# A change to a kernel

A Trainium2 kernel in raw Bass. Each change is traced through the code before it is run; then its result is given, and at the end why.

## The inputs

From the reference program:

~~~python
kernel_name = 'mk_conv_seq_d4_conv_nhwc256_r4_2fbc25'
~~~

The reference program's inputs, by name, type and shape:

~~~text
x: float32 [8, 16, 16, 64]
L0_conv_wq: float32 [64, 8]
L0_conv_bq: float32 [8]
L0_conv_wk: float32 [64, 8]
L0_conv_bk: float32 [8]
L0_conv_wv: float32 [64, 64]
L0_conv_bv: float32 [64]
L1_conv_gn_scale: float32 [64]
L1_conv_gn_bias: float32 [64]
L1_conv_Wq: float32 [64, 64]
L1_conv_bq: float32 [64]
L1_conv_Wk: float32 [64, 64]
L1_conv_bk: float32 [64]
L1_conv_Wv: float32 [64, 64]
L1_conv_bv: float32 [64]
L1_conv_Wo: float32 [64, 64]
L1_conv_bo: float32 [64]
L2_conv_in_proj_w: float32 [192, 64]
L2_conv_in_proj_b: float32 [192]
L2_conv_out_w: float32 [64, 64]
L2_conv_out_b: float32 [64]
L2_conv_w1: float32 [256, 64]
L2_conv_b1: float32 [256]
L2_conv_w2: float32 [64, 256]
L2_conv_b2: float32 [64]
L2_conv_g1: float32 [64]
L2_conv_beta1: float32 [64]
L2_conv_g2: float32 [64]
L2_conv_beta2: float32 [64]
L3_conv_w1: float32 [1, 1, 64, 128]
L3_conv_b1: float32 [128]
L3_conv_g1: float32 [128]
L3_conv_be1: float32 [128]
L3_conv_m1: float32 [128]
L3_conv_v1: float32 [128]
L3_conv_w2: float32 [3, 3, 4, 128]
L3_conv_b2: float32 [128]
L3_conv_g2: float32 [128]
L3_conv_be2: float32 [128]
L3_conv_m2: float32 [128]
L3_conv_v2: float32 [128]
L3_conv_w3: float32 [1, 1, 128, 64]
L3_conv_b3: float32 [64]
~~~

## The kernel

This version passes the check below. Parts that the changes do not touch are left out, as marked.

~~~python
from contextlib import ExitStack
import concourse.bass as bass
from concourse import mybir
F32 = mybir.dt.float32
F32R = mybir.dt.float32r
ALU = mybir.AluOpType
ACT = mybir.ActivationFunctionType
AX = mybir.AxisListType
IMAGES, SIDE, CH = 8, 16, 64
TOK = SIDE * SIDE
PAIRS = IMAGES // 2
GROUPS = PAIRS // 2
BLK = TOK // 128
RC = CH // 8
HEADS, HD = 8, 8
DFF = 256
FH = DFF // 128
CM = 128
PAD = SIDE + 2
HEX_RUNS = [[(-1, 0), (0, 0), (1, 0)], [(0, -1), (0, 1)], [(1, -1), (-1, 1)]]
NB = sum(len(run) for run in HEX_RUNS)
EPS_GN, EPS_LN, EPS_BN = 1e-6, 1e-5, 1e-3
# ... lines 23 to 32 stand in the diff
COLS = COL["L2_conv_b1"] + FH
CHUNKS, CONV_BLOCKS, TAPS = 2 * GROUPS, CM // 32, 9
PACKS = {
    "p0": [("wqk0", 128), ("vcol", COLS)],
    "pv": [("wv0_bd", 128), ("ident", 128)],
    "p1": [("wq1_bd", 128), ("wk1_bd", 128), ("wv1T_bd", 128), ("wo1_bd", 128), ("pairavg", 128),
# ... lines 39 to 45 stand in the diff
def build(nc, t, out):
    ctx = ExitStack()
    with ctx:
# ... lines 49 to 52 left out
        quad = ctx.enter_context(nc.psum_tensor("quad", [128, 4, 512], F32))
        low = [ctx.enter_context(nc.psum_tensor(f"bank{i}", [128, 512], F32)) for i in range(4, 6)]
        duo = ctx.enter_context(nc.psum_tensor("duo", [128, 1024], F32))
        bank = [quad[:, i, :] for i in range(4)] + [b[:, :] for b in low] + [duo[:, 0:512], duo[:, 512:1024]]
        S_BANK = bank[0:4]
        T_BANK = bank[4]
        O_BANK = bank[5]
        W_BANK = bank[6:8]
        HEX_BANK = [bank[7], bank[6]]
        D_BANK = bank[4:6]
        head_cast = sb("head_cast", 128, 2 * PAIRS, 128)
        epsln = sb("epsln", 128, 1)
        minus_half = sb("minus_half", 128, 1 + CHUNKS)
# ... lines 66 to 68 left out
        table = {}
        for p, parts in PACKS.items():
            at = 0
            for name, n in parts:
                table[name] = packed[p][:, at:at + n]
                at += n
        vcol, ident, centre = table["vcol"], table["ident"], table["centre"]
        inT = table["inT_bd"].rearrange("p (k m) -> p k m", k=3)
        head_sum = table["head_sum"]
# ... lines 78 to 84 stand in the diff
        cb = sb("cb", 128, 3)
        qb8 = sb("qb8", 128, 1)
        bnv = sb("bnv", 128, 1 + CHUNKS)
        bnr = sb("bnr", 128, 1 + CHUNKS)
        bninv = sb("bninv", 128, 1 + CHUNKS)
        c1s = sb("c1s", 128, 2, CM)
        centre_g = sb("centre_g", 128, 128)
        x2 = sb("x2", 128, GROUPS, 512)
        b1f = sb("b1f", 128, FH)
        b3f = sb("b3f", 128, 1)
        bnsh1 = sb("bnsh1", 128, 1)
        ctaps = sb("ctaps", 128, TAPS, 32)
        bnsh = sb("bnsh", 128, 1 + CHUNKS)
# ... lines 98 to 100 left out
        v0 = sb("v0", 128, PAIRS * BLK, 128)
# ... lines 102 to 129 left out
        w1g = sb("w1g", 128, DFF)
# ... lines 131 to 147 left out
        tables_in = {p: sem(f"{p}_in") for p in PACKS}
# ... lines 149 to 153 left out
        pool_step = sem("pool_step")
# ... lines 155 to 160 left out
        k0_sb = sem("k0_sb")
        v0_ps, v0_sb = sem("v0_ps"), sem("v0_sb")
# ... lines 163 to 169 left out
        stats_sb, gstats_ps, gstats_sb = sem("stats_sb"), sem("gstats_ps"), sem("gstats_sb")
# ... lines 171 to 183 left out
        affine_w, affine_b = sem("affine_w"), sem("affine_b")
# ... lines 185 to 187 left out
        bn_ready, bnrow_ps, taps_ready = sem("bn_ready"), sem("bnrow_ps"), sem("taps_ready")
        c3_ps, fin_sb = sem("c3_ps"), sem("fin_sb")
        def col(name, k=0):
            r = COL[name] + k
            return vcol[:, r:r + 1]
# ... lines 193 to 202 left out
        def key_product(engine, j, r):
            k0, n = RUN_START[r], len(HEX_RUNS[r])
            return engine.tensor_tensor(
                products[j][:, k0:k0 + n, :].rearrange("p k (a b) -> p k a b", b=SIDE),
                rep(q2[:, j, :].rearrange("p (a b) -> p a b", b=SIDE), n),
# ... lines 208 to 215 stand in the diff
        CONV2_BANKS = [bank[7], bank[4], bank[0], bank[1]]
        EARLY_TAPS, FIRST_TAPS = 2, 3
# ... lines 218 to 224 stand in the diff
        RUN_START = [0, 3, 5]
        SEVENTH_ADDED = (0, 1, 2)
        QUARTERS, QTOK = 4, TOK // 4
        def quarter_rows(q):
            return slice(32 * q, 32 * q + 32)
# ... lines 230 to 235 left out
        def flat(ap):
            return ap.rearrange("p a b -> p (a b)")
# ... lines 238 to 244 left out
        def _(sp):
# ... lines 246 to 248 left out
            sp.dma_start(packed["p2"][:, :], t["p2"]).then_inc(tables_in["p2"], 16)
            for n, (b, columns) in enumerate(RESULTS):
# ... lines 251 to 254 left out
        def _(pool):
            g = nc.gpsimd
            g.memset(pads[:, :, :, :, :].rearrange("p a b c d -> p (a b c d)"), 0.0).then_inc(zeroed, 1)
            g.memset(flat(head_cast[:, :, :]), 0.0).then_inc(pool_step, 1)
            g.memset(minus_half[:, :], -0.5).then_inc(pool_step, 1)
            g.memset(epsln[:, :], EPS_LN).then_inc(pool_step, 1)
            g.memset(epsgn[:, :], 0.0).then_inc(pool_step, 1)
            pool.wait_ge(pool_step, 4)
# ... lines 263 to 267 left out
            pool.wait_ge(tables_in["p0"], 16)
            pool.wait_ge(zeros_ready, 1)
            borders = [(buf, k, h) for buf, k in ((k2, 1), (v2, 2)) for h in range(GROUPS)]
            for j in range(PAIRS):
                pool.wait_ge(gvar_ready, j + 1)
                g.tensor_tensor(grs[:, j:j + 1], gvar[:, j:j + 1], minus_half[:, 0:1], ALU.pow)\
                    .then_inc(grs_ready, 1)
# ... lines 275 to 282 stand in the diff
                total, terms = value_sums[j][:, :, half], products[j][:, :, half]
                ins = g.tensor_tensor(total, terms[:, 0:NB - 1:2, :], terms[:, 1:NB - 1:2, :], ALU.add)
                if j in SEVENTH_ADDED:
                    ins.then_inc(avsum_part, 1)
                    pool.wait_ge(avsum_part, m + 1)
                    ins = g.tensor_tensor(total[:, 2, :], total[:, 2, :], terms[:, NB - 1, :], ALU.add)
                ins.then_inc(avsum_sb, 1)
            pool.wait_ge(affine_w, 1)
            for gr in range(GROUPS):
                pool.wait_ge(xhat_sb, 3 + gr)
                g.tensor_scalar(x2[:, gr, :], xhat[:, 2 + gr, :], col("L2_conv_g2"), b3f[:, :], ALU.mult, ALU.add)\
                    .then_inc(x2_ready, 1)
        @block.scalar
        def _(act):
            s = nc.scalar
            for p in ("p0", "pv", "p1"):
                act.dma_start(packed[p][:, :], t[p]).then_inc(tables_in[p], 16)
            s.preload_act_table_set("natural_log_exp_and_others")
            act.wait_ge(tables_in["p0"], 16)
            s.activation(qb8[:, :], col("L1_conv_bq"), ACT.Copy, scale=CH ** -0.5).then_inc(qb8_ready, 1)
            def queries0(gr):
# ... lines 304 to 310 stand in the diff
                    act.wait_ge(norm_done, BLK * (n - 2))
                for b in range(BLK):
                    s.activation(prob[:, n % 3, b, :], S_BANK[n % 4][:, b * TOK:(b + 1) * TOK], ACT.Exp,
                                 bias=nmax[:, n, b:b + 1], accum_out=rsum[:, n, b:b + 1]).then_inc(exp_done, 1)
            def copy_probT(n):
                act.wait_ge(probT_ps, n + 1)
                if n >= 4:
                    act.wait_ge(pv_ps, n // 2 - 1)
                s.activation(flat(probT[:, n % 4, :, :]), T_BANK, ACT.Copy).then_inc(probT_sb, 1)
            def keys_queries1(j):
                if j == 0:
                    act.wait_ge(qb8_ready, 1)
                act.wait_ge(qkv1_ps, 3 * j + 1)
                s.activation(q1[:, j, :], W_BANK[0][:, 0:TOK], ACT.Identity, bias=qb8[:, :],
                             scale=CH ** -0.5).then_inc(q1_sb, 1)
                act.wait_ge(qkv1_ps, 3 * j + 2)
                s.activation(k1[:, j, :], W_BANK[1][:, 0:TOK], ACT.Identity, bias=col("L1_conv_bk"))\
                    .then_inc(k1_sb, 1)
            def values1(j):
                act.wait_ge(qkv1_ps, 3 * j + 3)
                s.activation(flat(v1[:, 2 * j:2 * j + 2, :]), W_BANK[0][:, 0:TOK], ACT.Copy).then_inc(v1_sb, 1)
            def keys_queries2(j):
                act.wait_ge(kv2_border, 4)
                act.wait_ge(qkv2_ps, projections2(j, 0))
                s.activation(q2[:, j, :], PROJ2[j][0][:, 0:TOK], ACT.Identity, bias=col("in_proj_b", 0))\
                    .then_inc(q2_sb, 1)
                act.wait_ge(qkv2_ps, projections2(j, 1))
                s.activation(k2[:, j, 1:1 + SIDE, 1:1 + SIDE],
                             PROJ2[j][1][:, 0:TOK].rearrange("p (a b) -> p a b", b=SIDE),
                             ACT.Identity, bias=col("in_proj_b", 1)).then_inc(k2_sb, 1)
            def values2(j):
                act.wait_ge(qkv2_ps, projections2(j, 2))
                s.activation(v2[:, j, 1:1 + SIDE, 1:1 + SIDE],
                             PROJ2[j][2][:, 0:TOK].rearrange("p (a b) -> p a b", b=SIDE),
                             ACT.Identity, bias=col("in_proj_b", 2)).then_inc(v2_sb, 1)
            def hex_exps(gr):
                act.wait_ge(hex_shift, gr + 1)
                s.activation(flat(sexp[:, gr, :, :]), flat(sexp[:, gr, :, :]), ACT.Exp,
                             scale=float(HD) ** -0.5).then_inc(hex_exp, 1)
            def prepared2():
                act.wait_ge(prep2_ps, 1)
                s.activation(outc[:, :], PREP2_BANK[:, 0:128], ACT.Copy)
                s.activation(flat(w2c[:, :, :]), PREP2_BANK[:, 128:256], ACT.Copy)
                s.activation(cb[:, 0:2], PREP2_BANK[:, 256:258], ACT.Copy).then_inc(prep2_sb, 1)
# ... lines 355 to 377 stand in the diff
            hex_exps(0)
            values2(3)
# ... lines 380 to 389 left out
            def inverse_std(n):
                act.wait_ge(var_ps, n + 1)
                s.activation(lnv[:, n % 2, :], bank[6], ACT.Ln, bias=epsln[:, :]).then_inc(lnv_sb, 1)
# ... lines 393 to 396 left out
            def relu_ff(gr, h):
# ... lines 398 to 400 left out
                s.activation(hidden[gr][:, h, 0, :], bank[h], ACT.Relu, bias=b1f[:, h:h + 1]).then_inc(ff_act, 1)
            def conv1_out(gr):
# ... lines 403 to 407 left out
                s.activation(middle(c), image_rows(bank[c]), ACT.Relu, bias=bnsh1[:, :]).then_inc(c1_act, 1)
            def conv2_out(gr):
                act.wait_ge(c2_ps, gr + 1)
                c = 2 * gr
                for h in range(2):
                    dst, src = halves_of(c, h)
                    s.activation(dst, src, ACT.Relu, bias=bnsh[:, 1 + c:2 + c]).then_inc(c2_act, 1)
# ... lines 415 to 432 left out
        def _(dve):
            v = nc.vector
            step = [0]
            def done(ins):
                step[0] += 1
                ins.then_inc(dve_step, 1)
                dve.wait_ge(dve_step, step[0])
            v.memset(zeros[:, :], 0.0).then_inc(zeros_ready, 1)
            dve.wait_ge(tables_in["p0"], 16)
            def keys0(gr):
                dve.wait_ge(qk0_ps, gr + 1)
                v.tensor_scalar(k0[:, gr, :], L0_BANKS[1][:, 0:TOK], col("L0_conv_bk"), 0.0, ALU.add, ALU.max)\
# ... lines 445 to 453 stand in the diff
                                AX.X, ALU.max, negate=True).then_inc(max_ready, 1)
            def normalise(n):
                dve.wait_ge(exp_done, BLK * (n + 1))
                done(v.reciprocal(rrec[:, n, :], rsum[:, n, :]))
                if n >= 2:
                    dve.wait_ge(probT_ps, n - 1)
                for b in range(BLK):
                    v.tensor_scalar(probn[:, n % 2, b, :], prob[:, n % 3, b, :], rrec[:, n, b:b + 1], None,
                                    ALU.mult).then_inc(norm_done, 1)
            def residual(p):
                j = p % PAIRS
                dve.wait_ge(pv_ps, p + 1)
                bias, src, dst = (col("L0_conv_bv"), xT, yT) if p < PAIRS else (cb[:, 2:3], yT, zT)
                v.scalar_tensor_tensor(out=dst[:, j, :], in0=OUT_BANK[p][:, 0:TOK], scalar=bias, in1=src[:, j, :],
                                       op0=ALU.add, op1=ALU.add).then_inc(attn_out, 1)
            def stats(j):
                dve.wait_ge(attn_out, j + 1)
                done(v.bn_stats(bnst[:, j, :], yT[:, j, :]))
                v.bn_aggr(mv[:, j, :], bnst[:, j, :]).then_inc(stats_sb, 1)
            def group_variance(j):
                dve.wait_ge(gstats_ps, j + 1)
                dve.wait_ge(eps_ready, 1)
                v.tensor_tensor(gmv[:, j, :], O_BANK[:, 0:3], epsgn[:, :], ALU.add).then_inc(gstats_sb, 1)
                dve.wait_ge(gstats_sb, j + 1)
                v.scalar_tensor_tensor(out=gvar[:, j:j + 1], in0=gmv[:, j, 2:3], scalar=gmv[:, j, 2:3],
                                       in1=gmv[:, j, 1:2], op0=ALU.mult, op1=ALU.add).then_inc(gvar_ready, 1)
            def group_norm(j):
                dve.wait_ge(grs_ready, j + 1)
                done(v.tensor_scalar(gsc[:, j:j + 1], grs[:, j:j + 1], col("L1_conv_gn_scale"), None, ALU.mult))
                done(v.scalar_tensor_tensor(out=gbi[:, j:j + 1], in0=gmv[:, j, 0:1], scalar=gsc[:, j:j + 1],
                                            in1=col("L1_conv_gn_bias"), op0=ALU.mult, op1=ALU.subtract))
                v.tensor_scalar(hT[:, j, :], yT[:, j, :], gsc[:, j:j + 1], gbi[:, j:j + 1],
                                ALU.mult, ALU.subtract).then_inc(h_ready, 1)
            def prepared():
                dve.wait_ge(prep_ps, 1)
# ... lines 489 to 508 stand in the diff
                for r in runs:
# ... lines 510 to 553 stand in the diff
                done(v.tensor_reduce(smax[:, gr, :], sc.rearrange("p (k n) -> p n k", k=NB), AX.X, ALU.max))
                v.tensor_tensor(sexp[:, gr, :, :], sc.rearrange("p (k n) -> p k n", k=NB), rep(smax[:, gr, :], NB),
                                ALU.subtract).then_inc(hex_shift, 1)
            def weights(gr):
                dve.wait_ge(hexsum_ps, gr + 1)
                done(v.reciprocal(srec[:, gr, :], hex_sums(gr)))
                v.tensor_tensor(att[:, gr, :, :], sexp[:, gr, :, :], rep(srec[:, gr, :], NB), ALU.mult)\
                    .then_inc(att_sb, 1)
            def weighted_values(j):
                for h in range(2):
                    dve.wait_ge(cast_ps, QUARTERS * j + 2 * h + 2)
                    tokens = slice(128 * h, 128 * h + 128)
                    for k0, run in zip(RUN_START, HEX_RUNS):
                        k1 = k0 + len(run)
                        ins = v.tensor_tensor(products[j][:, k0:k1, tokens], cast_half(h)[:, k0:k1, :, :],
                                              hexview(v2, j, run, SIDE // 2, SIDE // 2 * h), ALU.mult)
                    ins.then_inc(avprod_sb, 2)
            key_products(2)
            shifted_scores(0)
            key_products(3)
# ... lines 574 to 580 left out
            def conv_weights():
                dve.wait_ge(bnrow_ps, 1)
                for i in range(2):
                    v.scalar_tensor_tensor(out=c1s[:, i, :], in0=c1[:, i, :], scalar=col("L2_conv_g2"),
# ... lines 585 to 587 left out
                v.tensor_tensor(ctaps[:, :, :], ctap, rep(bank[7][:, 128:160], TAPS), ALU.mult).then_inc(taps_ready, 1)
            def layer_norm(n):
                gr = n % 2
                dve.wait_ge(rstd_sb, n + 1)
                v.scalar_tensor_tensor(out=xhat[:, n, :], in0=D_BANK[gr], scalar=cb[:, n // 2:n // 2 + 1],
                                       in1=rstd[:, gr, :], op0=ALU.add, op1=ALU.mult).then_inc(xhat_sb, 1)
            def relu_ff(gr):
                if gr == 0:
                    dve.wait_ge(affine_b, FH)
                for h in range(FH):
                    dve.wait_ge(ff_ps, FH * gr + h + 1)
                    v.tensor_scalar(hidden[gr][:, h, 1, :], bank[FH + h], b1f[:, h:h + 1], 0.0,
                                    ALU.add, ALU.max).then_inc(ff_dve, 1)
# ... lines 601 to 607 left out
            def conv2_out(gr):
                dve.wait_ge(c2_ps, gr + 1)
                c = 2 * gr + 1
                for h in range(2):
                    dst, src = halves_of(c, h)
                    v.tensor_scalar(dst, src, bnsh[:, 1 + c:2 + c], 0.0, ALU.add, ALU.max).then_inc(c2_dve, 1)
# ... lines 614 to 633 left out
        def _(pe):
            mm = nc.tensor.matmul
            def keep_warm(b, n):
                for _ in range(n):
                    mm(b, zeros[:, 0:128], zeros[:, 0:512], start=True, stop=True)
            pe.wait_ge(zeros_ready, 1)
            keep_warm(bank[0], WARM_UP)
            pe.wait_ge(tables_in["p0"], 16)
            def project0(gr):
                if gr:
                    pe.wait_ge(q0_sb, 1)
                    pe.wait_ge(k0_sb, 1)
                for j in range(2):
                    pe.wait_ge(x_in[2 * gr + j], 16)
                    for n in range(2):
                        ins = mm(L0_BANKS[n][64 * j:64 * j + 64, 0:TOK],
                                 table["wqk0"][:, 64 * n:64 * n + 64], xT[:, 2 * gr + j, :],
                                 start=True, stop=True)
                ins.then_inc(qk0_ps, 1)
# ... lines 653 to 666 stand in the diff
                if p < PAIRS:
                    pe.wait_ge(q0_sb, p // 2 + 1)
                    pe.wait_ge(k0_sb, p // 2 + 1)
                    q, k, height, first = q0[:, p // 2, :], k0[:, p // 2, :], 32, 64 * (p % 2)
                else:
                    pe.wait_ge(q1_sb, p - PAIRS + 1)
                    pe.wait_ge(k1_sb, p - PAIRS + 1)
                    q, k, height, first = q1[:, p - PAIRS, :], k1[:, p - PAIRS, :], 64, 0
                for b in range(BLK):
                    for i in range(2):
                        own = slice(first + height * i, first + height * i + height)
                        ins = mm(S_BANK[2 * (p % 2) + i][:, b * TOK:(b + 1) * TOK], q[own, b * 128:b * 128 + 128],
# ... lines 679 to 686 stand in the diff
                    pe.wait_ge(probT_sb, n)
                for mb in range(BLK):
                    for b in range(BLK):
                        ins = nc.tensor.transpose(T_BANK[:, mb * TOK + b * 128:mb * TOK + b * 128 + 128],
                                                  probn[:, n % 2, b, mb * 128:mb * 128 + 128], ident)
                ins.then_inc(probT_ps, 1)
# ... lines 693 to 700 stand in the diff
                    pe.wait_ge(gstats_sb, p)
                if p < PAIRS:
                    val = v0
                else:
                    pe.wait_ge(v1_sb, j + 1)
                    val = v1
                for mb in range(BLK):
                    for i in range(2):
                        ins = mm(OUT_BANK[p][64 * i:64 * i + 64, 0:TOK], val[:, 2 * j + mb, 64 * i:64 * i + 64],
                                 probT[:, (2 * p + i) % 4, mb, :], start=mb == 0, stop=mb == BLK - 1)
                ins.then_inc(pv_ps, 1)
            def prepare():
                pe.wait_ge(tables_in["p1"], 16)
                pe.wait_ge(q0_sb, 2)
                mm(W_BANK[0][:, 0:128], table["wv1T_bd"], table["wo1_bd"], start=True, stop=True)
                mm(W_BANK[0][:, 128:129], table["wo1_bd"], col("L1_conv_bv"), start=True, stop=True)\
                    .then_inc(prep_ps, 1)
            def prepare2():
                pe.wait_ge(tables_in["p2"], 16)
                pe.wait_ge(v2_sb, PAIRS)
                b = PREP2_BANK
                mm(b[:, 0:128], table["outw_bd"], centre, start=True, stop=True)
                for h in range(FH):
                    mm(b[:, 128 + h * CH:128 + h * CH + CH], table["w2"][:, h * 128:h * 128 + 128],
                       centre[:, 0:CH], start=True, stop=True)
                mm(b[:, 256:257], centre, col("L2_conv_out_b"), start=True, stop=True)
                mm(b[:, 257:258], centre, col("L2_conv_b2"), start=True, stop=False)
                mm(b[:, 257:258], centre, col("L2_conv_beta1"), start=False, stop=True)
                for h in range(FH):
                    ins = mm(b[:, 258 + h:259 + h], table["w1T"][0:64, 128 * h:128 * h + 128],
                             col("L2_conv_beta1")[0:64], start=True, stop=True)
                ins.then_inc(prep2_ps, 1)
            def group_stats(j):
                pe.wait_ge(stats_sb, j + 1)
                mm(O_BANK[:, 0:2], table["pairavg"], mv[:, j, :], start=True, stop=True)
                mm(O_BANK[:, 2:3], table["pairdiff"], mv[:, j, 0:1], start=True, stop=True)\
                    .then_inc(gstats_ps, 1)
            def project1(j):
# ... lines 739 to 745 stand in the diff
                if j:
                    pe.wait_ge(k1_sb, j)
                mm(W_BANK[1][:, 0:TOK], table["wk1_bd"], hT[:, j, :], start=True, stop=True).then_inc(qkv1_ps, 1)
            def project1_values(j):
                pe.wait_ge(q1_sb, j + 1)
                for b in range(BLK):
                    ins = mm(W_BANK[0][:, b * 128:b * 128 + 128],
                             hT[:, j, b * 128:b * 128 + 128], wvo1[:, :], start=True, stop=True)
                ins.then_inc(qkv1_ps, 1)
            def project2(j, k):
                if k == 0:
                    pe.wait_ge(attn_out, PAIRS + j + 1)
                    if j == 0:
                        pe.wait_ge(tables_in["p2"], 16)
                        pe.wait_ge(v1_sb, PAIRS)
                        pe.wait_ge(k1_sb, PAIRS)
                    if j == 1:
                        pe.wait_ge(v2_sb, 1)
                    if j == 2:
                        pe.wait_ge(exp_done, BLK * NATT)
                    if j == 3:
                        pe.wait_ge(probT_sb, NATT)
                if k == 1 and j == 1:
                    pe.wait_ge(k2_sb, 1)
                if k == 2 and j < 2:
                    pe.wait_ge(q2_sb, j + 1)
                mm(PROJ2[j][k][:, 0:TOK], inT[:, k, :], zT[:, j, :], start=True, stop=True).then_inc(qkv2_ps, 1)
            def head_sums(j):
                gr, jp = j // 2, j % 2
                if jp == 0:
                    pe.wait_ge(v2_sb, 2)
                    pe.wait_ge(k2_sb, 2)
                pe.wait_ge(products_sb, j + 1)
                for q in range(QUARTERS):
                    ins = mm(hex_scores(gr)[quarter_rows(q), :], head_sum[:, 16 - 16 * jp:48 - 16 * jp],
                             products[j][:, :, QTOK * q:QTOK * q + QTOK], start=jp == 0, stop=jp == 1)
                if jp == 1:
                    ins.then_inc(hexs_ps, 1)
            def exp_sums(gr):
                pe.wait_ge(hex_exp, gr + 1)
# ... lines 786 to 829 stand in the diff
                    pe.wait_ge(consts, 1)
                    pe.wait_ge(k2_sb, PAIRS)
# ... lines 832 to 834 left out
                for q in quarters:
                    if j:
                        pe.wait_ge(avprod_sb, QUARTERS * (j - 1) + 2 * (q // 2) + 2)
                    mm(bank[q][:, 0:NB * QTOK], head_cast[quarter_rows(q), 2 * q + jp, :],
                       flat(att[quarter_rows(q), gr, :, :]), start=True, stop=True).then_inc(cast_ps, 1)
            def centre_input(gr):
# ... lines 841 to 844 left out
                mm(D_BANK[gr], centre, zT[:, 2 * gr:2 * gr + 2, :].rearrange("p a b -> p (a b)"),
                   start=True, stop=False)
            def out_single(j):
                o = D_BANK[j // 2][:, TOK * (j % 2):TOK * (j % 2) + TOK]
                pe.wait_ge(avprod_sb, QUARTERS * j + QUARTERS)
                mm(o, outc[:, :], products[j][:, NB - 1, :], start=False, stop=False)
            def out_sums(j):
# ... lines 852 to 855 left out
                for k in range(NB // 2):
                    ins = mm(o, outc[:, :], value_sums[j][:, k, :], start=False,
# ... lines 858 to 864 stand in the diff
                    column = bass.AP(tensor=b.tensor, offset=b.offset, ap=[list(b.ap[0]), [0, 32 if k else 128]])
                    if k == 0:
                        mm(bank[7][:, 0:128], column, ident, start=True, stop=True)
                        continue
                    for r in range(CONV_BLOCKS):
                        rows = slice(32 * r, 32 * r + 32)
                        mm(bank[7][rows, 128:160], column, ident[:, rows], start=True, stop=True)
                mm(bank[7][:, 256:257], c1[0:64, 0, :], col("L2_conv_beta2")[0:64], start=True, stop=True)\
                    .then_inc(bnrow_ps, 1)
            def variance(n):
# ... lines 875 to 879 left out
                mm(bank[6], table["mean64"], sq[:, n % 2, :], start=True, stop=True).then_inc(var_ps, 1)
            def feed_forward1(gr, h):
                pe.wait_ge(affine_w, 1)
# ... lines 883 to 888 left out
                for i in range(2):
                    own = slice(64 * i, 64 * i + 64)
                    ins = mm(bank[FH * i + h], w1g[own, 128 * h:128 * h + 128], xhat[own, gr, :],
                             start=True, stop=True)
                ins.then_inc(ff_ps, 1)
            def feed_forward2(gr):
                mm(D_BANK[gr], centre_g[:, :], xhat[:, gr, :], start=True, stop=False)
# ... lines 896 to 902 left out
            def conv1(gr):
# ... lines 904 to 908 left out
                for i in range(2):
                    own = slice(64 * i, 64 * i + 64)
                    mm(bank[2 * gr + i], c1s[own, i, :], xhat[own, 2 + gr, :], start=True, stop=True).then_inc(c1_ps, 1)
# ... lines 912 to 925 left out
            def conv3(n):
# ... lines 927 to 933 left out
                for k, done_sem in enumerate((c2_act, c2_dve)):
# ... lines 935 to 978 left out
def packed_inputs(inputs):
    import numpy as np
    f = {k: np.asarray(v) for k, v in inputs.items()}
    part = {name: np.zeros((128, n), np.float32) for p in PACKS.values() for name, n in p}
    def diagonal(name, w):
        part[name][0:64, 0:64] = w
        part[name][64:128, 64:128] = w
    for i in range(2):
        for k, w in enumerate(("L0_conv_wq", "L0_conv_wk")):
            part["wqk0"][64 * i:64 * i + 64, 64 * k + 32 * i:64 * k + 32 * i + RC] = f[w]
    for k, b in enumerate(("L0_conv_bq", "L0_conv_bk")):
        for n in range(4):
# ... lines 991 to 998 stand in the diff
    for h in range(FH):
        part["vcol"][:, COL["L2_conv_b1"] + h] = f["L2_conv_b1"][128 * h:128 * h + 128]
# ... lines 1001 to 1006 left out
    for k in range(3):
        w = f["L2_conv_in_proj_w"][CH * k:CH * k + CH].T
        for i in range(2):
            part["inT_bd"][64 * i:64 * i + 64, 128 * k + 64 * i:128 * k + 64 * i + 64] = w
    part["w1T"][:, :] = np.concatenate([f["L2_conv_w1"].T] * 2)
    for i in range(2):
        part["c1"][64 * i:64 * i + 64, CM * i:CM * i + CM] = f["L3_conv_w1"][0, 0]
    part["w2"][0:CH, :] = f["L2_conv_w2"]
    for r in range(CONV_BLOCKS):
        for ty in range(3):
            for tx in range(3):
                for g in range(8):
                    at, m = 32 * (3 * ty + tx) + 4 * g, 32 * r + 4 * g
# ... lines 1020 to 1027 stand in the diff
    part["pairdiff"][:, :] = np.kron(np.eye(64), np.array([[0.5, -0.5], [-0.5, 0.5]]))
    part["mean64"][:, :] = np.kron(np.eye(2), np.full((64, 64), 1.0 / CH))
    part["centre"][:, :] = np.eye(128) - np.kron(np.eye(2), np.full((64, 64), 1.0 / CH))
    part["head_sum"][:, 16:32] = np.kron(np.eye(16), np.ones((HD, 1)))
    arrays = {p: np.concatenate([part[name] for name, _ in parts], axis=1) for p, parts in PACKS.items()}
    x = f["x"].reshape(PAIRS, 2, TOK, CH)
    arrays["xT"] = np.ascontiguousarray(x.transpose(1, 3, 0, 2).reshape(128, PAIRS * TOK))
    return arrays
def kernel(**inputs):
    import numpy as np
# ... lines 1038 to 1046 left out
    y = np.asarray(r.results[0][_OUT]).reshape(2, CH, PAIRS, TOK)
    return np.ascontiguousarray(y.transpose(2, 0, 3, 1).reshape(IMAGES, SIDE, SIDE, CH))
~~~

## The check

Each version is built for the chip and then run in the instruction-level simulator with its race detector on. The run must end, and the outputs must be finite and agree with the reference within bounds. A version can fail by a data race, a semaphore race, a deadlock, NaN or inf, wrong values, a read of memory that it has not written, or a refusal by the build. The simulator fills memory that was never written with NaN and refuses most reads of bytes that still belong to an earlier tile.

## Change 1, to the kernel above

~~~diff
--- before.py
+++ after.py
@@ -23,10 +23,9 @@
 VEC64 = ["L1_conv_gn_scale", "L1_conv_gn_bias", "L1_conv_bq", "L1_conv_bk", "L1_conv_bv",
          "L0_conv_bv", "L1_conv_bo", "L2_conv_out_b", "L2_conv_b2",
          "L2_conv_g1", "L2_conv_beta1", "L2_conv_g2", "L2_conv_beta2", "L3_conv_b3"]
-VEC128 = ["L3_conv_b1", "L3_conv_g1", "L3_conv_be1", "L3_conv_m1", "L3_conv_v1"]
-TURNED = ["L3_conv_b2", "L3_conv_g2", "L3_conv_be2", "L3_conv_m2", "L3_conv_v2"]
+BN_PARTS = ["b", "g", "be", "m", "v"]
 COL = {"L0_conv_bq": 0, "L0_conv_bk": 1}
-for _name in VEC64 + VEC128:
+for _name in VEC64:
     COL[_name] = len(COL)
 COL["in_proj_b"] = len(COL)
 COL["L2_conv_b1"] = len(COL) + 2
@@ -39,7 +38,7 @@
            ("centre", 128), ("pairdiff", 128)],
     "p2": [("inT_bd", 3 * 128), ("outw_bd", 128), ("w1T", DFF), ("w2", DFF),
            ("mean64", 128), ("head_sum", 48), ("c1", 2 * CM), ("ctap", TAPS * 32), ("c3", CHUNKS * CH),
-           ("bn2", len(TURNED) * CHUNKS)],
+           ("bn", len(BN_PARTS) * (1 + CHUNKS))],
 }
 def pack_width(pack):
     return sum(n for _, n in PACKS[pack])
@@ -78,7 +77,7 @@
         c1 = table["c1"].rearrange("p (i m) -> p i m", i=2)
         ctap = table["ctap"].rearrange("p (t m) -> p t m", t=TAPS)
         c3 = table["c3"].rearrange("p (c m) -> p c m", c=CHUNKS)
-        bn2 = {name: table["bn2"][:, CHUNKS * k:CHUNKS * k + CHUNKS] for k, name in enumerate(TURNED)}
+        bn = {name: table["bn"][:, (1 + CHUNKS) * k:(1 + CHUNKS) * (k + 1)] for k, name in enumerate(BN_PARTS)}
         wvo1 = sb("wvo1", 128, 128)
         outc = sb("outc", 128, 128)
         w2c = sb("w2c", 128, FH, CH)
@@ -208,8 +207,10 @@
                 hexview(k2, j, HEX_RUNS[r]), ALU.mult)
         block = ctx.enter_context(nc.Block())
         NATT = 2 * IMAGES
-        QK2_SLOTS, V2_SLOTS = (13, 15), (14, 16)
-        L0_BANKS = (bank[6], bank[7], bank[5])
+        ROUNDS = NATT // 2
+        STEADY = 2 + PAIRS
+        L0_BANKS = (bank[6], bank[7])
+        V0_BANKS = (bank[5], bank[7])
         PREP_BANK = bank[5]
         RESULTS = [(bank[5], slice(0, 512))] + \
             [(bank[2 + h][:, 0:TOK], slice(512 + TOK * h, 512 + TOK * h + TOK)) for h in range(2)]
@@ -218,7 +219,6 @@
         WARM_UP = 1
         def projections2(j, k):
             return 3 * j + k + 1 if j < 2 else 2 * j + k + 3 if k < 2 else j + 9
-        PREPARE = 3
         OUT_BANK = [O_BANK] * (NATT // 2 - 1) + [S_BANK[3]]
         PROJ2 = [(bank[6], bank[7], bank[6])] * 2 + [(bank[2], bank[0], bank[1]), (bank[3], bank[4], bank[5])]
         PREP2_BANK = bank[5]
@@ -275,8 +275,21 @@
                 buf, k, h = borders[j]
                 g.tensor_scalar(buf[:, 2 * h:2 * h + 2, :, :].rearrange("p a b c -> p (a b c)"),
                                 zeros[:, :], col("in_proj_b", k), None, ALU.add).then_inc(kv2_border, 1)
-            pool.wait_ge(bn_ready, 1)
-            g.tensor_tensor(bnr[:, :], bnv[:, :], minus_half[:, :], ALU.pow).then_inc(bn_ready, 1)
+            pool.wait_ge(tables_in["p2"], 16)
+            pool.wait_ge(tables_in["p1"], 16)
+            g.tensor_scalar(bnr[:, :], bn["v"], EPS_BN, None, ALU.add).then_inc(pool_step, 1)
+            g.tensor_tensor(bnv[:, :], bn["b"], bn["m"], ALU.subtract).then_inc(pool_step, 1)
+            pool.wait_ge(pool_step, 5)
+            g.tensor_tensor(bnr[:, :], bnr[:, :], minus_half[:, :], ALU.pow).then_inc(pool_step, 1)
+            g.tensor_scalar(w1g[:, :], table["w1T"], col("L2_conv_g1"), None, ALU.mult)
+            g.tensor_scalar(centre_g[:, :], centre, col("L2_conv_g1"), None, ALU.mult)
+            g.tensor_tensor(b3f[:, :], col("L3_conv_b3"), col("L2_conv_beta2"), ALU.add).then_inc(affine_w, 1)
+            pool.wait_ge(pool_step, 7)
+            g.tensor_tensor(bninv[:, :], bnr[:, :], bn["g"], ALU.mult).then_inc(pool_step, 1)
+            pool.wait_ge(pool_step, 8)
+            g.tensor_tensor(bnv[:, :], bnv[:, :], bninv[:, :], ALU.mult).then_inc(pool_step, 1)
+            pool.wait_ge(pool_step, 9)
+            g.tensor_tensor(bnsh[:, :], bnv[:, :], bn["be"], ALU.add).then_inc(bn_ready, 1)
             for m in range(2 * PAIRS):
                 j, half = m // 2, slice(128 * (m % 2), 128 * (m % 2) + 128)
                 pool.wait_ge(avprod_sb, 2 * m + 2)
@@ -304,7 +317,6 @@
                 act.wait_ge(qk0_ps, gr + 1)
                 qb = L0_BANKS[0]
                 s.activation(q0[:, gr, :], qb[:, 0:TOK], ACT.Relu, bias=col("L0_conv_bq")).then_inc(q0_sb, 1)
-            queries0(0)
             def exps(n):
                 act.wait_ge(max_ready, n + 1)
                 if n >= 3:
@@ -355,23 +367,27 @@
                 for h in range(FH):
                     s.activation(b1f[:, h:h + 1], PREP2_BANK[:, 258 + h:259 + h], ACT.Identity,
                                  bias=col("L2_conv_b1", h)).then_inc(affine_b, 1)
-            for n in range(NATT + 1):
-                if n in (7, 9, 11, 13):
-                    values1((n - 7) // 2)
-                if n < NATT:
-                    exps(n)
-                if n == 1:
-                    queries0(1)
-                if n in (6, 8, 10, 12):
-                    keys_queries1(n // 2 - 3)
-                if 2 <= n <= NATT:
-                    copy_probT(n - 2)
-                if n == NATT:
-                    copy_probT(n - 1)
-                if n in QK2_SLOTS:
-                    keys_queries2(QK2_SLOTS.index(n))
-                if n in V2_SLOTS:
-                    values2(V2_SLOTS.index(n))
+            queries0(0)
+            exps(0)
+            exps(1)
+            exps(2)
+            queries0(1)
+            exps(3)
+            for u in range(ROUNDS):
+                copy_probT(2 * u)
+                if 0 < u < ROUNDS - 1:
+                    exps(2 * u + 2)
+                if 2 <= u < STEADY:
+                    keys_queries1(u - 2)
+                if u >= STEADY:
+                    keys_queries2(u - STEADY)
+                copy_probT(2 * u + 1)
+                if 0 < u < ROUNDS - 1:
+                    exps(2 * u + 3)
+                if 2 <= u < STEADY:
+                    values1(u - 2)
+                if u >= STEADY:
+                    values2(u - STEADY)
             keys_queries2(2)
             keys_queries2(3)
             values2(2)
@@ -445,9 +461,7 @@
                     .then_inc(k0_sb, 1)
             def values0(gr):
                 dve.wait_ge(v0_ps, gr + 1)
-                v.tensor_copy(flat(v0[:, 4 * gr:4 * gr + 4, :]), L0_BANKS[2]).then_inc(v0_sb, 1)
-            keys0(0)
-            values0(0)
+                v.tensor_copy(flat(v0[:, 4 * gr:4 * gr + 4, :]), V0_BANKS[gr]).then_inc(v0_sb, 1)
             def maxes(n):
                 dve.wait_ge(scores_ps, n + 1)
                 v.tensor_reduce(nmax[:, n, :], S_BANK[n % 4].rearrange("p (b m) -> p b m", b=BLK),
@@ -489,20 +503,6 @@
                 v.tensor_copy(wvo1[:, :], W_BANK[0][:, 0:128])
                 v.tensor_tensor(cb[:, 2:3], W_BANK[0][:, 128:129], col("L1_conv_bo"), ALU.add)\
                     .then_inc(prep_sb, 1)
-            def batch_norm_variances():
-                dve.wait_ge(tables_in["p2"], 16)
-                v.tensor_scalar(bnv[:, 0:1], col("L3_conv_v1"), EPS_BN, None, ALU.add)
-                v.tensor_scalar(bnv[:, 1:1 + CHUNKS], bn2["L3_conv_v2"], EPS_BN, None, ALU.add).then_inc(bn_ready, 1)
-            def batch_norm():
-                dve.wait_ge(bn_ready, 2)
-                for k, (gm, b, mn, be) in ((slice(0, 1), [col("L3_conv_" + x) for x in ("g1", "b1", "m1", "be1")]),
-                                           (slice(1, 1 + CHUNKS),
-                                            [bn2["L3_conv_" + x] for x in ("g2", "b2", "m2", "be2")])):
-                    v.tensor_tensor(bnv[:, k], b, mn, ALU.subtract)
-                    done(v.tensor_tensor(bninv[:, k], bnr[:, k], gm, ALU.mult))
-                    done(v.tensor_tensor(bnv[:, k], bnv[:, k], bninv[:, k], ALU.mult))
-                    ins = v.tensor_tensor(bnsh[:, k], bnv[:, k], be, ALU.add)
-                ins.then_inc(bn_ready, 1)
             def key_products(j, runs=(0, 1, 2)):
                 dve.wait_ge(q2_sb, j + 1)
                 dve.wait_ge(k2_sb, j + 1)
@@ -510,44 +510,41 @@
                     ins = key_product(v, j, r)
                 if r == len(HEX_RUNS) - 1:
                     ins.then_inc(products_sb, 1)
-            for n in range(NATT + 1):
-                if n < NATT:
-                    maxes(n)
-                if n in (5, 7, 9, 11):
-                    group_variance((n - 5) // 2)
-                if n in (6, 8, 10, 12):
-                    group_norm((n - 6) // 2)
-                if 1 <= n <= NATT:
-                    normalise(n - 1)
-                if n == 2:
-                    keys0(1)
-                if n == 3:
+            keys0(0)
+            maxes(0)
+            maxes(1)
+            maxes(2)
+            normalise(0)
+            keys0(1)
+            maxes(3)
+            normalise(1)
+            normalise(2)
+            values0(0)
+            for u in range(1, ROUNDS):
+                if u < ROUNDS - 1:
+                    maxes(2 * u + 2)
+                else:
+                    key_products(0, (0,))
+                normalise(2 * u + 1)
+                residual(u - 1)
+                if u <= PAIRS:
+                    stats(u - 1)
+                if u == 1:
                     values0(1)
-                if n == NATT:
-                    key_products(0, (2,))
-                    key_products(1, (0,))
-                if 4 <= n <= NATT and n % 2 == 0:
-                    residual((n - 4) // 2)
-                if n == NATT:
-                    key_products(1, (1,))
-                    residual(n // 2 - 1)
-                    key_products(1, (2,))
-                if n in (4, 6, 8, 10):
-                    stats((n - 4) // 2)
-                if n == NATT - 2:
-                    key_products(0, (0,))
-                if n == NATT - 1:
-                    key_products(0, (1,))
-                if n == 2:
-                    batch_norm_variances()
-                if n == PREPARE + 1:
+                if u < ROUNDS - 1:
+                    maxes(2 * u + 3)
+                if u <= PAIRS:
+                    group_variance(u - 1)
+                if u < ROUNDS - 1:
+                    normalise(2 * u + 2)
+                if u == 1:
                     prepared()
-                if n == 13:
-                    batch_norm()
-                    v.tensor_scalar(w1g[:, :], table["w1T"], col("L2_conv_g1"), None, ALU.mult)
-                    v.tensor_scalar(centre_g[:, :], centre, col("L2_conv_g1"), None, ALU.mult)
-                    v.tensor_tensor(b3f[:, :], col("L3_conv_b3"), col("L2_conv_beta2"), ALU.add)\
-                        .then_inc(affine_w, 1)
+                if u <= PAIRS:
+                    group_norm(u - 1)
+            key_products(0, (1, 2))
+            key_products(1, (0,))
+            residual(ROUNDS - 1)
+            key_products(1, (1, 2))
             def shifted_scores(gr):
                 dve.wait_ge(hexs_ps, gr + 1)
                 sc = hex_scores(gr)
@@ -653,14 +650,13 @@
             def project0_values(gr):
                 pe.wait_ge(tables_in["pv"], 16)
                 if gr:
-                    pe.wait_ge(v0_sb, 1)
+                    pe.wait_ge(k0_sb, 2)
                 for j in range(2):
                     for b in range(BLK):
-                        ins = mm(L0_BANKS[2][:, (2 * j + b) * 128:(2 * j + b + 1) * 128],
+                        ins = mm(V0_BANKS[gr][:, (2 * j + b) * 128:(2 * j + b + 1) * 128],
                                  xT[:, 2 * gr + j, b * 128:b * 128 + 128], table["wv0_bd"],
                                  start=True, stop=True)
                 ins.then_inc(v0_ps, 1)
-            project0(0)
             def scores(p):
                 if p >= 2:
                     pe.wait_ge(exp_done, BLK * (2 * p - 2))
@@ -679,8 +675,6 @@
                                  k[own, :], start=True, stop=True)
                         if b == BLK - 1:
                             ins.then_inc(scores_ps, 1)
-            scores(0)
-            project0_values(0)
             def transposes(n):
                 pe.wait_ge(norm_done, BLK * (n + 1))
                 if n >= 1:
@@ -693,8 +687,8 @@
             def attend(p):
                 j = p % PAIRS
                 pe.wait_ge(probT_sb, 2 * p + 2)
-                if p == 0:
-                    pe.wait_ge(v0_sb, 2)
+                if p in (0, 2):
+                    pe.wait_ge(v0_sb, p // 2 + 1)
                 if 0 < p < NATT // 2 - 1:
                     pe.wait_ge(attn_out, p)
                 if 0 < p <= PAIRS:
@@ -739,7 +733,7 @@
                 pe.wait_ge(h_ready, j + 1)
                 if j == 0:
                     pe.wait_ge(prep_sb, 1)
-                    pe.wait_ge(k0_sb, 2)
+                    pe.wait_ge(v0_sb, 2)
                 else:
                     pe.wait_ge(v1_sb, j)
                 mm(W_BANK[0][:, 0:TOK], table["wq1_bd"], hT[:, j, :], start=True, stop=True).then_inc(qkv1_ps, 1)
@@ -786,44 +780,46 @@
                 for k in range(NB):
                     ins = mm(hex_sums(gr), ident, sexp[:, gr, k, :], start=k == 0, stop=k == NB - 1)
                 ins.then_inc(hexsum_ps, 1)
-            for n in range(NATT):
-                if n == 0:
-                    project0(1)
-                if n == 3:
+            project0(0)
+            scores(0)
+            scores(1)
+            project0(1)
+            project0_values(0)
+            transposes(0)
+            scores(2)
+            transposes(1)
+            scores(3)
+            for u in range(1, ROUNDS):
+                transposes(2 * u)
+                attend(u - 1)
+                if u == 1:
                     project0_values(1)
-                if n in (5, 7, 9, 11):
-                    group_stats((n - 5) // 2)
-                if n in (7, 9, 11, 13):
-                    project1_values((n - 7) // 2)
-                if n >= 2:
-                    transposes(n - 2)
-                if n % 2 and n < NATT - 1:
-                    scores((n + 1) // 2)
-                if n == PREPARE:
+                if 2 <= u < STEADY:
+                    project1(u - 2)
+                if u >= STEADY:
+                    project2(u - STEADY, 0)
+                    project2(u - STEADY, 1)
+                transposes(2 * u + 1)
+                if u <= PAIRS:
+                    group_stats(u - 1)
+                if u == 1:
                     prepare()
-                if n >= 4 and n % 2 == 0:
-                    attend((n - 4) // 2)
-                if n in (6, 8, 10, 12):
-                    project1((n - 6) // 2)
-                if n in QK2_SLOTS:
-                    project2(QK2_SLOTS.index(n), 0)
-                    project2(QK2_SLOTS.index(n), 1)
-                if n == V2_SLOTS[0]:
-                    project2(0, 2)
-            transposes(NATT - 2)
-            project2(1, 2)
-            transposes(NATT - 1)
-            attend(NATT // 2 - 2)
-            attend(NATT // 2 - 1)
+                if 2 <= u < STEADY:
+                    project1_values(u - 2)
+                if u >= STEADY:
+                    project2(u - STEADY, 2)
+                if 2 <= u < STEADY:
+                    scores(u + 2)
+            attend(ROUNDS - 1)
             project2(2, 0)
             project2(2, 1)
             project2(3, 0)
             project2(3, 1)
             head_sums(0)
             head_sums(1)
-            head_sums(2)
             project2(2, 2)
             project2(3, 2)
+            head_sums(2)
             def cast(j, quarters=range(QUARTERS)):
                 gr, jp = j // 2, j % 2
                 if j == 0:
@@ -858,7 +854,7 @@
                              stop=j % 2 == 1 and k == NB // 2 - 1)
                 ins.then_inc(av_used, 1)
             def batch_norm_rows():
-                pe.wait_ge(bn_ready, 3)
+                pe.wait_ge(bn_ready, 1)
                 pe.wait_ge(att_sb, 1)
                 for k in range(2):
                     b = bninv[:, k:k + 1]
@@ -991,8 +987,6 @@
             part["vcol"][32 * n:32 * n + RC, k] = f[b]
     for name in VEC64:
         part["vcol"][:, COL[name]] = np.concatenate([f[name], f[name]])
-    for name in VEC128:
-        part["vcol"][:, COL[name]] = f[name]
     for k in range(3):
         b = f["L2_conv_in_proj_b"][CH * k:CH * k + CH]
         part["vcol"][:, COL["in_proj_b"] + k] = np.concatenate([b, b])
@@ -1020,8 +1014,10 @@
                     part["ctap"][m:m + 4, at:at + 4] = f["L3_conv_w2"][ty, tx, :, m:m + 4]
     for c in range(CHUNKS):
         part["c3"][:, CH * c:CH * c + CH] = np.roll(f["L3_conv_w3"][0, 0], 32 * c, axis=0)
-        for k, name in enumerate(TURNED):
-            part["bn2"][:, CHUNKS * k + c] = np.roll(f[name], 32 * c)
+        for k, name in enumerate(BN_PARTS):
+            part["bn"][:, (1 + CHUNKS) * k + 1 + c] = np.roll(f["L3_conv_" + name + "2"], 32 * c)
+    for k, name in enumerate(BN_PARTS):
+        part["bn"][:, (1 + CHUNKS) * k] = f["L3_conv_" + name + "1"]
     eye = np.eye(128, dtype=np.float32)
     part["ident"][:, :] = eye
     part["pairavg"][:, :] = np.kron(np.eye(64), np.full((2, 2), 0.5))
~~~

### Trace

1. The hunks in order.
 - Names: `VEC128` and `TURNED` become `BN_PARTS`; `vcol` loses five columns.
 - Pack p2: `bn2` (20 columns) becomes `bn` (5 × 5 = 25), with five views of 5 columns.
 - Constants: `ROUNDS = 8`, `STEADY = 6`, `L0_BANKS` is banks 6 and 7, `V0_BANKS` is banks 5 and 7, `PREPARE` goes.
 - Pool: batch norm, `w1g`, `centre_g`, `b3f`; semaphores `pool_step`, `affine_w`, `bn_ready`.
 - ACT: `queries0`, `exps`, `copy_probT` and projections reordered.
 - DVE: `values0` bank, batch norm removed, loop rewritten in rounds.
 - PE: `project0_values` wait, `attend` waits on `v0_sb`, `project1` waits on `v0_sb` 2, loop rewritten, `head_sums(2)` moved.
 - `batch_norm_rows` waits on `bn_ready` 1; host packing follows `BN_PARTS`.

2. Packing. Each view is `(1 + CHUNKS) * k` to `(1 + CHUNKS) * (k+1)`, 5 wide. The host fills offset 0 with `"L3_conv_" + name + "1"` and offsets 1 to 4 with rolled `name + "2"`. All 25 columns are written with the right names. `bnr`, `bnv`, `bninv`, `bnsh` and `minus_half` are also 5 wide. The widths agree.

3. Pool chain. Four increments precede `pool.wait_ge(pool_step, 4)`. The epsilon add makes 5, the subtraction 6, the power 7, `bninv` 8, the product 9. The in-place power follows wait 5; `bninv` follows wait 7; the product follows 8; `bnsh` follows 9. Is a small read across cores stale? The Trainium skill's GPSIMD page says consecutive Pool instructions are no barrier between cores, but every dependent step here waits on completion. `w1g` and `centre_g` carry no increment; each core serves its share in order and `b3f` completes only when all eight cores have finished it, so `affine_w` covers them. No PSUM operand appears. Inputs from p0, p1 and p2 are waited for. This chain closes.

4. `bn_ready` now reaches 1, and the printed PE wait asks for 1. `conv_weights` waits on `bnrow_ps`, behind that PE wait. Consumers in left-out lines cannot be checked.

5. First rounds, PE: `project0(0)`, `scores(0)`, `scores(1)`, `project0(1)`, `project0_values(0)`, `transposes(0)`, `scores(2)`, `transposes(1)`, `scores(3)`. `scores(2)` needs `exp_done` 4, met by exps 0 and 1. Its `q0_sb` 2 and `k0_sb` 2 come from `queries0(1)` after exps 2 and `keys0(1)` after normalise 0. `transposes(1)` needs `probT_sb` 1, from `copy_probT(0)` after exps 3; exps 3 needs maxes 3, which `scores(1)` feeds. `normalise(2)` needs `probT_ps` 1, from `transposes(0)`. No cycle so far.

6. Round 1. DVE: maxes 4, normalise 3, residual 0, stats 0, `values0(1)`, maxes 5, `group_variance(0)`, normalise 4, `prepared()`, `group_norm(0)`. PE: `transposes(2)`, `attend(0)`, `project0_values(1)`, `transposes(3)`, `group_stats(0)`, `prepare()`. `attend(0)` needs copies 0 and 1 and `v0_sb` 1. Bank 7 is rewritten after `k0_sb` 2, and `project1(0)` waits for `v0_sb` 2. Bank 5 passes from `values0(0)` to `attend(0)` by `v0_sb` 1. `attend(1)` reads `v0` blocks 2 and 3, in the first half; `attend(2)` waits for the second half. Bank ownership closes.

7. What orders the table reads in round 1? The new order is:
 `if u <= PAIRS: group_stats(u - 1)`
 `if u == 1: prepare()`
 `group_stats` has one wait, `pe.wait_ge(stats_sb, j + 1)`, then reads `table["pairavg"]` and `table["pairdiff"]`. Both lie in pack `p1`. PE's wait `pe.wait_ge(tables_in["p1"], 16)` stands inside `prepare()`, now after that read. In the earlier order `prepare()` ran at n = 3 and the first `group_stats` at n = 5, so the wait came first.

8. Does another path supply p1's completion? PE's earlier table waits are p0 at the start and pv in `project0_values`. The writer is `act.dma_start(packed[p][:, :], t[p]).then_inc(tables_in[p], 16)` for p0, pv, p1 in turn. pv is issued before p1 and has its own semaphore, so pv's 16 proves nothing of p1. `stats_sb` comes from DVE, whose chain is `attn_out`, `pv_ps`, `v0_sb`, the exps and maxes; it waits on p0 only. ACT's printed work in this path waits on p0 and never on p1. Pool's printed p1 wait follows its whole `PAIRS` loop, which needs `gvar_ready`, itself behind `group_stats`. Left-out Pool lines before that loop do not feed `stats_sb(0)` in the printed chain. The p1 DMA write and the two PE reads are therefore unordered.

9. Middle round u = 3. PE `transposes(6)` needs normalise 6 from DVE round 2. `attend(2)` needs `attn_out` 2 and `gstats_sb` 2. `project1(1)` needs `h_ready` 2 and `v1_sb` 1. `scores(5)` needs `exp_done` 16, from exps 7 in ACT round 2, and `q1_sb` 2, from round 3. DVE maxes 8 needs `scores(4)`, issued at the end of PE round 2. `copy_probT(6)` needs `pv_ps` 2. All advance.

10. Last rounds. ACT reaches exps 15 at u = 6. `project2(0, 0)` needs `attn_out` 5, given by residual 4 in DVE round 5. `project2(1, 0)` needs `v2_sb` 1, from ACT round 6. `attend(7)` writes bank 3 after `probT_sb` 16, which follows exps 15. The `qkv2_ps` order 7, 8, 9, 10, 11, 12 agrees with `projections2`. Is bank 6 free for `head_sums(2)`? `head_sums(0)` waited for `v2_sb` 2, so it is. `products_sb` rises once per pair, on run 2. No deadlock appears.

11. Weighing. The riskiest access is the first `group_stats(0)` read of p1. It lacks ordering on every schedule, though the load may well finish early enough for right numbers. A race detector judging order should report it. The missing order is the first and structural fault. No other fault is found in the printed code. The forecast is a data race on the p1 table between its DMA and the PE matmuls.

Verdict before the run: it fails with a data race (chance of passing: 7 in 100).

### Result

The version failed with a data race.

~~~text
RaceCondition: Single-core race (core 0)
READ(p1) without proper synchronization with prior op WRITE(p1) that updates p1_in to 16, but this READ only waited on p1_in >= 0. The prior op is SDMA packets on HWDGE queue of Activation (qActDynamicHW) engines 0,1,2,3,4,5,6,7,8,9,10,11,12,13,14,15 (#2 on engine 0).
Prior Instruction I-142 : ACT DMACopy out=[dt.float32@p1_set:[[896, 128], [1, 896]]] in=[dt.float32@in_p1_set:[[896, 128], [1, 896]]] queue=qActDynamicHW mode=Copy oob_is_err=True cce_op=AluOpType.bypass single_packet=False ant_dge_precooked=True  update:S[p1_in]+=16
Current Instruction I-791 :  PE Matmult wait:S[stats_sb]>=1 out=[dt.float32@bank5_set:[[512, 128], [1, 2]]] in=[dt.float32@mv_set:[[8, 128], [1, 2]], dt.float32@p1_set+512:[[896, 128], [1, 128]]] start_tensor_calc=True stop_tensor_calc=True tile_size=(128, 128) tile_position=(0, 0) 
~~~

## Why change 1 failed

Another version passed the same check. Against the failing version:

~~~diff
--- before.py
+++ after.py
@@ -725,6 +725,8 @@
                              col("L2_conv_beta1")[0:64], start=True, stop=True)
                 ins.then_inc(prep2_ps, 1)
             def group_stats(j):
+                if j == 0:
+                    pe.wait_ge(tables_in["p1"], 16)
                 pe.wait_ge(stats_sb, j + 1)
                 mm(O_BANK[:, 0:2], table["pairavg"], mv[:, j, :], start=True, stop=True)
                 mm(O_BANK[:, 2:3], table["pairdiff"], mv[:, j, 0:1], start=True, stop=True)\
~~~

Pack `p1` is loaded by ACT's `dma_start(...).then_inc(tables_in[p], 16)`. On PE, the wait on `tables_in["p1"]` stood only inside `prepare()`. In the passing kernel `prepare()` ran at `n == PREPARE`, that is 3, and `group_stats(0)` at n = 5, so that wait protected the same matmuls.

Change 1 puts `group_stats(u - 1)` ahead of `if u == 1: prepare()`. The first matmul of `group_stats(0)`, I-791, then waits only on `stats_sb` >= 1 and reads `table["pairavg"]`. Four 128-column tables precede `pairavg` in `p1`, which gives the `p1_set+512` of the message. Nothing in the printed chain behind `stats_sb` waits on p1, hence "only waited on p1_in >= 0" against I-142.

The repair adds `if j == 0: pe.wait_ge(tables_in["p1"], 16)` ahead of both matmuls. It also covers `pairdiff` and the later calls, and it cures the fault.

The deciding rule is in the message and in the Trainium skill's DMA page: data has landed only at the full increment, and the pv wait, on the semaphore of a DMA issued before p1, proves nothing of p1. A chip could read stale SBUF and compute wrong group statistics if the load were late. How often that happens is not run.

The trace in hindsight. The forecast was right. Step 7 decided it by finding the p1 wait inside `prepare()`, now after the first read, and step 8 closed the other paths: PE's p0 and pv waits, the DVE chain behind `stats_sb`, and Pool's later p1 wait. The message names the same table, semaphore and matmul. Steps 4 and 8 touch left-out Pool or consumer lines, and the bank 6 claim of step 10 rests on `hex_scores`, which is not printed. The pass with only the added wait settles, for the simulator, the doubts of steps 3 to 6, 9 and 10 on Pool, banks and deadlock.

To carry over. When a loop is reordered, list for each moved call the DMA-loaded tables it reads, and check that the same engine, or something it waits on, has already waited for that load's full semaphore count; a wait inside a sibling call protects only what is issued after it.
